# Last block's score path split into an early and a late part, with its own PSUM places for the score words and the aggregate

A Trainium2 kernel in raw Bass, reviewed for correctness before it was run.

## The reference

~~~python
import numpy as np
import jax
import jax.numpy as jnp
def _softmax(x, axis=-1):
    return jax.nn.softmax(x, axis=axis)
def _gelu(x):
    return jax.nn.gelu(x, approximate=True)
def _silu(x):
    return jax.nn.silu(x)
def _sigmoid(x):
    return jax.nn.sigmoid(x)
def _layernorm(x, axis=-1, eps=1e-05):
    m = jnp.mean(x, axis=axis, keepdims=True)
    v = jnp.var(x, axis=axis, keepdims=True)
    return (x - m) / jnp.sqrt(v + eps)
def _scatter_add(tgt, idx, src, axis=0):
    return tgt.at[idx].add(src)
def _segment_sum(src, seg, n):
    return jax.ops.segment_sum(src, seg, n)
kernel_name = 'mk_gnn_preln_d1_gnn_r8_42dbf4'
def setup_inputs(seed: int=0):
    np.random.seed(seed)
    _w = jnp.asarray
    def _rec_inputs():
        import jax
        import jax.numpy as jnp
        _gk = jax.random.key(seed)
        x = -0.0003713 + 1 * jax.random.normal(jax.random.fold_in(_gk, 1), (12500, 128), jnp.float32)
        src = jax.random.randint(jax.random.fold_in(_gk, 2), (200000,), 0, 12500, jnp.int32)
        dst = jax.random.randint(jax.random.fold_in(_gk, 3), (200000,), 0, 12500, jnp.int32)
        _o = jnp.argsort(dst, stable=True)
        src = src[_o]
        dst = dst[_o]
        edge_weight = jax.random.uniform(jax.random.fold_in(_gk, 12), (200000,), jnp.float32, 0.0, 0.999999)
        return (x, src, dst, edge_weight)
    x, src, dst, edge_weight = _rec_inputs()
    def _L0_gnn_setup():
        import jax
        import jax.numpy as jnp
        import numpy as np
        N = 12500
        D = 128
        M = 200000
        TOPK = 16
        DECAY_LAMBDA = 1.0
        key = jax.random.key(seed)
        ks = jax.random.split(key, 7)
        scale = 1.0 / np.sqrt(D)
        return {'node_feats': jax.random.normal(ks[0], (N, D), jnp.float32), 'edge_index': jax.random.randint(ks[1], (2, M), 0, N, dtype=jnp.int64), 'edge_dt': jax.random.uniform(ks[2], (M,), jnp.float32), 'W_self': jax.random.normal(ks[3], (D, D), jnp.float32) * scale, 'W_msg': jax.random.normal(ks[4], (D, D), jnp.float32) * scale, 'W_Q': jax.random.normal(ks[5], (D, D), jnp.float32) * scale, 'W_K': jax.random.normal(ks[6], (D, D), jnp.float32) * scale}
    _L0_gnn_all = _L0_gnn_setup()
    _L0_gnn_in = {k: v for k, v in _L0_gnn_all.items() if k in ('W_self', 'W_msg', 'W_Q', 'W_K')}
    del _L0_gnn_all
    return {'x': x, 'src': src, 'dst': dst, 'edge_weight': edge_weight, 'L0_gnn_W_self': _L0_gnn_in['W_self'], 'L0_gnn_W_msg': _L0_gnn_in['W_msg'], 'L0_gnn_W_Q': _L0_gnn_in['W_Q'], 'L0_gnn_W_K': _L0_gnn_in['W_K']}
def reference(x, src, dst, edge_weight, L0_gnn_W_self, L0_gnn_W_msg, L0_gnn_W_Q, L0_gnn_W_K):
    import jax
    import jax.numpy as jnp
    def _L0_gnn_ref(node_feats, edge_index, edge_dt, W_self, W_msg, W_Q, W_K):
        import jax
        import jax.numpy as jnp
        import numpy as np
        N = 12500
        D = 128
        M = 200000
        TOPK = 16
        DECAY_LAMBDA = 1.0
        n, d = node_feats.shape
        src, dst = (edge_index[0], edge_index[1])
        Qv = node_feats @ W_Q.T
        Ku = node_feats @ W_K.T
        score = jnp.einsum('md,md->m', Qv[dst], Ku[src]) * (1.0 / np.sqrt(d))
        score = score * jnp.exp(-DECAY_LAMBDA * edge_dt)
        order = jnp.lexsort((-score, dst))
        dst_s = dst[order]
        src_s = src[order]
        score_s = score[order]
        seg_start = jnp.searchsorted(dst_s, dst_s, side='left')
        rank = jnp.arange(dst_s.shape[0]) - seg_start
        keep = rank < TOPK
        neg_inf = jnp.float32(-jnp.inf)
        score_m = jnp.where(keep, score_s, neg_inf)
        seg_max = jax.ops.segment_max(score_m, dst_s, num_segments=n, indices_are_sorted=True)
        w = jnp.where(keep, jnp.exp(score_m - seg_max[dst_s]), 0.0)
        denom = jax.ops.segment_sum(w, dst_s, num_segments=n, indices_are_sorted=True)
        alpha = w / jnp.where(denom[dst_s] > 0, denom[dst_s], 1.0)
        msgs = node_feats[src_s] @ W_msg.T
        agg = jax.ops.segment_sum(alpha[:, None] * msgs, dst_s, num_segments=n, indices_are_sorted=True)
        return jax.nn.relu(node_feats @ W_self.T + agg)
    edge_index = jnp.stack([src, dst])
    h = jnp.maximum(_layernorm(x, axis=-1), 0.0)
    x = x + _L0_gnn_ref(h, edge_index, edge_weight, L0_gnn_W_self, L0_gnn_W_msg, L0_gnn_W_Q, L0_gnn_W_K)
    return x
_drawn_inputs = setup_inputs
def setup_inputs(seed=0):
    import zlib
    import numpy as np
    out = dict(_drawn_inputs(seed))
    spreads = {}
    factors = {}
    for name, (base, spread) in spreads.items():
        noise = np.random.default_rng([zlib.crc32(name.encode()), seed]).standard_normal(out[name].shape)
        drawn = base * np.exp(spread * noise) if base else spread * noise
        out[name] = jnp.asarray(drawn.astype(out[name].dtype))
    for name, factor in factors.items():
        out[name] = (out[name] * factor).astype(out[name].dtype)
    return out
~~~

## The kernel before

This version passed the check below.

Parts that the change does not touch are left out, as marked.

~~~python
import itertools
import concourse.bass as bass
from concourse import mybir
from contextlib import ExitStack
class Line:
    def __init__(self, sem, names):
        self.sem, self.names = sem, names
        self.done = 0
    def mark(self, ins, b, name):
        at = b * len(self.names) + self.names.index(name)
        assert at == self.done, (b, name, self.done)
        self.done += 1
        ins.then_inc(self.sem, 1)
    def at(self, b, name):
        return b * len(self.names) + self.names.index(name) + 1
    def wait(self, eng, b, name):
        if b >= 0:
            eng.wait_ge(self.sem, self.at(b, name))
def gnn_kernel(nc, x, src, dst, ew, w_self, w_msg, w_q, w_k, out):
    f32, i32, bf16, i16 = mybir.dt.float32, mybir.dt.int32, mybir.dt.bfloat16, mybir.dt.int16
    ALU, ACT, AX = mybir.AluOpType, mybir.ActivationFunctionType, mybir.AxisListType
    N, D, M = 12500, 128, 200000
    NB, B = 125, 100
    T, TP, SLOT = 18, 18, 48
    DW = 3 * SLOT + 2
    CAP = T * 128
    RUN = 1600
    NR = M // RUN
    CUT = 400
    MP = M + CAP
    ROWS = 98
    SCALE = 1.0 / D ** 0.5
    NEG = -3.0e38
    TAKEN = -3.4e38
    LEAST = -2.0e38
    TINY = 1.0e-30
    EPS = 1e-5
    GG = [4, 4, 4, 2, 4]
    GQ = [4, 4, 4, 4, 2]
    OC = [0, 6, 12, 18]
    RED = [8, 10]
    GP = [5, 5, 4, 4]
    SURE = 16
    AHEAD = 8
    CH = [16, 16, 16, 16, 16, 18]
    NCH = len(CH)
    C0 = [sum(CH[:c]) for c in range(NCH + 1)]
    RAW = 4
    NE = 7
    NI = 6
    LEAD_AT = 79
    LEAD_LESS = 34
    NM = 3
    PIECE = 4
    LEAD = 5
    CP = [1, 1, 1, 1, 1, 5]
    OWN = 14
    EVERY = 4
    FROM = 19
    BYSP = 22
    BYACT = -(-(128 - EVERY * BYSP) // EVERY)
    HEAD = 4
    H = nc.dram_tensor("H_table", [N, D], f32, kind="Internal").ap()
    D16 = nc.dram_tensor("D16_table", [1, MP], i16, kind="Internal").ap()
    SRC = nc.dram_tensor("SRC_table", [1, MP], i32, kind="Internal").ap()
    META = nc.dram_tensor("META_table", [4, MP], f32, kind="Internal").ap()
    ctx = ExitStack()
    with ctx:
        def sb(name, shape, dt=f32):
            return ctx.enter_context(nc.sbuf_tensor(name, shape, dt))
        def pb(name):
            return ctx.enter_context(nc.psum_tensor(name, [128, 512], f32))
        def sem(name):
            return ctx.enter_context(nc.semaphore(name))
# ... lines 75 to 83 left out
        A = sb("A", [128, 128])
        WsT = sb("WsT", [128, 128])
        WmT = sb("WmT", [128, 128])
        zc = sb("zc", [128, 1])
        epsc = sb("epsc", [128, 1])
        X = sb("X", [128, ROWS, 128])
# ... lines 90 to 102 left out
        Z = sb("Z", [128, 2 * T * 128])
# ... lines 104 to 123 left out
        MR = [sb(f"MR{q}", [128, 128]) for q in range(NM)]
# ... lines 125 to 134 left out
        P = X[:, 26 + 2 * T:26 + 3 * T, :].rearrange("p t d -> p (t d)")
        junk = X[:, 26 + 3 * T:26 + 4 * T, :].rearrange("p t d -> p (t d)")
        OT = [sb(f"OT{q}", [128, T, 128], bf16) for q in range(3)]
        O = [sb(f"O{q}", [128, T * 128], bf16) for q in range(3)]
# ... lines 139 to 143 left out
        XL = X[0:NR, 73:98, :].rearrange("p r d -> p (r d)")
# ... lines 145 to 158 left out
        DEG = sb("DEG", [128, B])
        CNT = sb("CNT", [128, B])
        pen = sb("pen", [128, SLOT])
        Sm = sb("Sm", [128, SLOT])
        S2 = sb("S2", [128, SLOT])
        over = sb("over", [128, SLOT])
        v8 = sb("v8", [128, 16])
        neg = sb("neg", [128, 1])
        ex = sb("ex", [128, SLOT])
        wk = sb("wk", [128, SLOT])
        den = sb("den", [128, 1])
        rden = sb("rden", [128, 1])
        V = sb("V", [128, 2])
        Vr = sb("Vr", [128, 2])
        V3 = sb("V3", [128, 3, 2], bf16)
        we = sb("we", [128, TP, 2])
        rd = sb("rd", [128, 2])
        Us = sb("Us", [128, 128])
        Os = sb("Os", [128, 128])
        ob = [sb(f"ob{q}", [128, 128]) for q in range(2)]
        def weighted(b):
            return P if b < B - 1 else junk
        hot = X[:, 16, 0:B]
        hrow = X[0:1, 17:21, :].rearrange("p a b -> p (a b)")
# ... lines 183 to 185 left out
        FM = sb("FM", [128, 4])
        fidx = sb("fidx", [128, 1], i32)
        fdl = sb("fdl", [128, 1])
        fs = sb("fs", [128, 2])
        tie = sb("tie", [128, 4])
        FE, FOT, FO, GF, DG, FW, FP, UA, EQ, KP, CU = (X[:, k, :] for k in range(11))
        C1, C2 = X[:, 12:14, :].rearrange("p a b -> p (a b)"), X[:, 14:16, :].rearrange("p a b -> p (a b)")
        FC = 16 + 128
        pAW = pb("pAW")
        pA, pW = pAW[:, 0:128], pAW[:, 128:128 + 6 * T].rearrange("p (t i v) -> p t i v", i=3, v=2)
        pBC = pb("pBC")
        pB, pC = pBC[:, 0:128], pBC[:, 128:256]
        pG = [pb(f"pG{g}") for g in range(3)]
        pS = pb("pS")
        pHM, pL = pS[:, 160:160 + TP], pS[:, 192:192 + TP]
        pU = pb("pU")
        pO = pU[:, 128:256]
        pM = pU[:, 256:384]
        pT = pb("pT")
        def gx(g):
            return pG[g][:, :] if g < 3 else pS[:, 256:512] if g == 3 else pT[:, :]
        s_x = [sem(f"s_x{c}") for c in range(NCH)]
        s_w = sem("s_w")
        s_dst = sem("s_dst")
        s_src = sem("s_src")
        s_ew = sem("s_ew")
        s_io = sem("s_io")
        s_v = sem("s_v")
        s_a = sem("s_a")
        s_p = sem("s_p")
        s_run = sem("s_run")
        s_ht = sem("s_ht")
        s_mt = sem("s_mt")
        s_ms = sem("s_ms")
        s_md = sem("s_md")
# ... lines 221 to 224 left out
        s_xb = [sem(f"s_xb{q}") for q in range(2)]
        s_st = [sem(f"s_st{q}") for q in range(2)]
        s_g = sem("s_g")
        s_er = sem("s_er")
        s_gp = [sem(f"s_gp{k}") for k in range(AHEAD)]
        s_relay = sem("s_relay")
        s_sc = sem("s_sc")
        s_own = sem("s_own")
        s_row = [sem(f"s_row{q}") for q in range(2)]
        s_fl = sem("s_fl")
        s_fg = sem("s_fg")
        s_tick = sem("s_tick")
        SEL = ["deg", "pen", "Shm", "Sl", "Sm", "m8a", "top", "mr1", "m8b", "thr", "cnt", "Vh", "Vr", "Vm", "Vl"]
        VM = Line(sem("VM"), [f"s{g}" for g in range(5)] + ["r0", "r1", "sd", "sh", "sr", "sm", "sl", "sw", "D"])
        VW = Line(sem("VW"), SEL + ["we", "dx", "ge", "w", "rec"])
        VF = Line(sem("VF"), ["mix", "fin"])
        VA = Line(sem("VA"), ["idx", "dec", "D01"])
        VB = Line(sem("VB"), ["Gr", "Gl"])
        VO = Line(sem("VO"), ["O0", "O1", "O2"])
        PG = Line(sem("PG"), ["Gx0", "Gx1", "Gx2", "Gx3"])
        PX = Line(sem("PX"), ["Gx4"])
        PT = Line(sem("PT"), [f"T{g}" for g in range(5)])
        PM = Line(sem("PM"), ["self", "agg0", "agg1", "agg2", "agg3", "out"])
        PS_ = Line(sem("PSc"), ["Sc"])
        PW = Line(sem("PW"), ["Wx"])
        PA = Line(sem("PA"), ["mT"])
        PB = Line(sem("PB"), ["hT", "G"])
        LP = Line(sem("LP"), ["P2", "P3"])
        AC = Line(sem("AC"), ["cp"])
        AX_ = Line(sem("AX"), ["den"])
        AE = Line(sem("AE"), ["ed"])
        AT = Line(sem("AT"), [f"T{g}" for g in range(5)])
        AU = Line(sem("AU"), ["self", "U"])
        AM = Line(sem("AM"), ["P0", "P1", "P2", "P3"])
        AB = Line(sem("AB"), ["hT", "Gh", "Gm"])
# ... lines 260 to 262 left out
        def owned(b):
            return FROM <= b < B and (b - FROM) % EVERY == 0
        def owned_before(b):
            return len([c for c in range(b) if owned(c)])
        def landed(eng, b, t):
            if b >= 0:
                k = t % AHEAD
                if t == OWN and owned(b):
                    n = owned_before(b)
                    eng.wait_ge(s_row[n % 2], 16 * 128 * (n // 2 + 1))
                else:
                    less = owned_before(b) if k == OWN % AHEAD else 0
                    eng.wait_ge(s_gp[k], 16 * ((1 if k < 2 else 2) * b + t // AHEAD + (0 if k == 1 else 1) - less))
        def share_of(b):
            for k in range(EVERY):
                if owned(b + 1 + EVERY - k):
                    return b + 1 + EVERY - k, k
            return None, 0
        def row_numbers(engine, b, lo, hi):
            return nc.values_load_multi_w_load_instructions(own[owned_before(b) % 2][0:1, lo:hi], engines=[engine], min_val=0, max_val=N - 1,
# ... lines 283 to 287 left out
        class Once:
            def __init__(self, sm, names):
                self.sem, self.names, self.done = sm, names, 0
            def mark(self, ins, name):
# ... lines 292 to 306 left out
        VS = Once(s_v, vn)
# ... lines 308 to 310 left out
        AS = Once(s_a, an + ["A", "WsT", "WmT", f"h{NCH - 1}", "rsqrt0", "raw0", "rsqrt1", "zero2", "raw1"]
                  + [f"{k}{b}" for b in range(2, RAW) for k in ("rsqrt", "raw")])
        PS = Once(s_p, ["src0", "smp", "last", "rb", "A", "WsT", "WmT"])
        IO = Once(s_io, ["iota", "pidx", "boff", "boffp", "thr", "eid", "cmask"])
# ... lines 315 to 324 left out
        RUNS = [(0, 112), (112, NR)]
        R_ = slice(0, NB)
# ... lines 327 to 333 left out
        def fetch(e, v):
            for k in (0, 1, 3):
                last = e.dma_start(FM[:, k:k + 1], META[k, bass.ds(v["e0"], 128)].rearrange("(p a) -> p a", a=1),
                                   allow_slow_non_contiguous=True).then_inc(s_fl, 16)
            return last
        SCORES = [
# ... lines 340 to 357 left out
        BEST = [
# ... lines 359 to 363 left out
        MIX = [
# ... lines 365 to 377 left out
        HEAVY = [
# ... lines 379 to 399 left out
        FLAGS = [
# ... lines 401 to 417 left out
        CLOSE = [step("SP", None)]
        def relay(eng, me):
# ... lines 420 to 422 left out
            v = {}
            def held(sm, value):
                eng.wait_ge(sm, value)
                eng.sem_inc(s_tick, 1)
            def walk(steps):
# ... lines 428 to 473 left out
        def _(eng):
            eng.dma_start(ms[:, :], src[0:T * 128].rearrange("(t e) -> t e", e=128)).then_inc(s_ms, 16)
            for p, q in RUNS:
                eng.dma_start(rawi[p:q, 1:], dst2[p:q, :]).then_inc(s_dst, 16)
            eng.dma_start(rawi[1:NR, 0:1], dst2[0:NR - 1, RUN - 1:RUN], allow_slow_non_contiguous=True).then_inc(s_dst, 16)
            def pieces(c):
                return [(0, 112, r, min(r + PIECE, C0[c + 1])) for r in range(C0[c], C0[c + 1], PIECE)] + [(112, 127, C0[c], C0[c + 1])]
# ... lines 481 to 498 left out
            def spread(b):
                q = b % 2
                VO.wait(eng, b - 2, "O2")
                eng.dma_start(dB[q][:, :], D16[0:1, bass.ds(begins.pop(b), CAP)].to_broadcast([128, CAP])).then_inc(s_db[q], 16)
            def load_h(b):
                q = b % 2
                PB.wait(eng, b - 2, "hT")
                eng.dma_start(hb[q][0:NB, :], H[b * NB:(b + 1) * NB, :]).then_inc(s_hb[q], 16)
            def take_h(b):
# ... lines 508 to 513 left out
            def load_x(b):
                q = b % 2
                VF.wait(eng, b - 2, "fin")
                eng.dma_start(xb[q][0:NB, :], x[b * NB:(b + 1) * NB, :]).then_inc(s_xb[q], 16)
            def store(b):
                VF.wait(eng, b, "fin")
                eng.dma_start(out[b * NB:(b + 1) * NB, :], ob[b % 2][0:NB, :]).then_inc(s_st[b % 2], 16)
            VS.wait(eng, "cp")
# ... lines 522 to 562 left out
            def own_numbers(b):
# ... lines 564 to 566 left out
                if n >= 2:
                    AU.wait(eng, b - 2 * EVERY - 3, "U")
                r = first_edge(mybir.EngineType.SP, b)
                eng.dma_start(own[n % 2][:, :], SRC[0:1, bass.ds(r + OWN * 128, 128)]).then_inc(s_own, 16)
            def own_rows(b, k):
                if k == 0:
                    PM.wait(eng, b - NE, "agg3")
                    AC.wait(eng, b - NE, "cp")
                    eng.wait_ge(s_own, 16 * (owned_before(b) + 1))
                lo, hi = BYSP * k, min(BYSP * (k + 1), 128)
# ... lines 577 to 603 left out
        def _(eng):
# ... lines 605 to 613 left out
            def gather(b, t, signal):
                q = b % NE
                return eng.indirect_dma_start(
                    out=Et[q][:, t * 128:(t + 1) * 128], out_offset=None, in_=x if b < RAW else H,
                    in_offset=bass.IndirectOffsetOnAxis(ap=idx[b % NI][:, t:t + 1], axis=0)).then_inc(signal, 16)
            total = eng.alloc_register("total")
            eng.reg_mov(total, 0)
# ... lines 621 to 625 left out
            def in_step(b, t):
                lead = max(0, LEAD_AT - b * LEAD_LESS // 10)
                a, u = divmod(b * SURE + t - lead, SURE)
                if u == 6:
                    AU.wait(eng, a - 3, "U")
            n = None
            for b in range(B):
                VA.wait(eng, b, "idx")
                in_step(b, 1)
                PM.wait(eng, b - NE, "agg3")
                if b == 2:
                    AS.wait(eng, "zero1")
                if b == RAW:
                    eng.wait_ge(s_ht, 16 * nht)
                    AS.wait(eng, "zero2")
                AC.wait(eng, b - NE, "cp")
                if b > 0:
                    for t in range(SURE, T):
# ... lines 644 to 679 left out
        def _(eng):
# ... lines 681 to 743 left out
            def norms(c):
# ... lines 745 to 755 left out
                VS.mark(eng.tensor_scalar(rows, rows, 0.0, None, ALU.max), f"h{c}")
            def run(*parts):
                parts = list(parts)
                while parts:
                    parts = [p for p in parts if next(p, "end") != "end"]
            R = slice(0, NB)
# ... lines 762 to 823 left out
            def rest_of_g(b):
                AB.wait(eng, b, "Gh")
                VB.wait(eng, b - 1, "Gl")
                yield VB.mark(eng.tensor_tensor(Gr[R, :], pB[R, :], G3[b % 2][R, 0, :], ALU.subtract), b, "Gr")
                AB.wait(eng, b, "Gm")
                yield VB.mark(eng.tensor_tensor(G3[b % 2][R, 2, :], Gr[R, :], G3[b % 2][R, 1, :], ALU.subtract), b, "Gl")
            def nodes_of(b):
                q = b % 2
# ... lines 832 to 836 left out
            def finish(b):
                q = b % 2
                PM.wait(eng, b, "out")
                eng.wait_ge(s_xb[q], 16 * (b // 2 + 1))
                if b >= 2:
                    eng.wait_ge(s_st[q], 16 * (b // 2))
                VW.wait(eng, b, "rec")
                yield VF.mark(eng.scalar_tensor_tensor(ob[q][R, :], pM[R, :], rd[R, q:q + 1], Os[R, :], ALU.mult, ALU.add), b, "mix")
                VF.wait(eng, b, "mix")
                yield VF.mark(eng.scalar_tensor_tensor(ob[q][R, :], ob[q][R, :], 0.0, xb[q][R, :], ALU.max, ALU.add), b, "fin")
            def scores(b):
                if b < RAW:
                    AS.wait(eng, f"raw{b}")
                for g in range(5):
                    if g == 0:
                        eng.wait_ge(s_er, b + 1)
                    for t in range(max(g0[g], 0 if b == 0 else 2), min(g0[g] + GG[g], SURE)):
                        if t != 1:
                            landed(eng, b, t)
                    if g < 4:
                        PG.wait(eng, b, f"Gx{g}")
                    else:
                        PX.wait(eng, b, "Gx4")
                    c0, n = g0[g] * 128, GG[g] * 128
                    if g == 3:
                        PS_.wait(eng, b - 1, "Sc")
                    yield VM.mark(eng.tensor_tensor(junk[:, c0:c0 + n], Et[b % NE][:, c0:c0 + n], gx(g)[:, 0:n], ALU.mult), b, f"s{g}")
                t = 0
                for k in range(2):
                    n = RED[k]
                    VM.wait(eng, b, "s1" if k == 0 else "s4")
                    yield VM.mark(eng.tensor_reduce(s[:, t:t + n], junk[:, t * 128:(t + n) * 128].rearrange("p (t d) -> p t d", d=128),
                                                    AX.X, ALU.add), b, f"r{k}")
                    t += n
            def split_scores(b):
                sv = sd[b % 2]
                VM.wait(eng, b, "r1")
                yield VM.mark(eng.tensor_tensor(sv[:, :], s[:, :], dec_[b % NI][:, :], ALU.mult), b, "sd")
                VM.wait(eng, b, "sd")
                yield VM.mark(eng.tensor_copy(s2[:, :, 1], sv[:, :]), b, "sh")
                VM.wait(eng, b, "sh")
                yield VM.mark(eng.tensor_tensor(sr[:, :], sv[:, :], s2[:, :, 1], ALU.subtract), b, "sr")
                VM.wait(eng, b, "sr")
                yield VM.mark(eng.tensor_copy(s2[:, :, 0], sr[:, :]), b, "sm")
                VM.wait(eng, b, "sm")
                yield VM.mark(eng.tensor_tensor(pL, sr[:, :], s2[:, :, 0], ALU.subtract), b, "sl")
                yield VM.mark(eng.tensor_copy(pHM, s2w), b, "sw")
            def spread_scores(b):
                PS_.wait(eng, b - 1, "Sc")
                VM.wait(eng, b, "sw")
                eng.tensor_tensor(DmW[:, :, 0:SLOT], D01[b % NI][:, :, :],
                                  pHM.unsqueeze(2).to_broadcast([128, T, SLOT]), ALU.mult)
                yield
                yield VM.mark(eng.tensor_tensor(Dm[:, :, 2 * SLOT:3 * SLOT], D01[b % NI][:, :, :],
                                                pL.unsqueeze(2).to_broadcast([128, T, SLOT]), ALU.mult), b, "D")
            def choose(b):
                def sel(name, ins):
                    VW.mark(ins, b, name)
                def after(name):
                    VW.wait(eng, b, name)
                PS_.wait(eng, b, "Sc")
                yield sel("deg", eng.tensor_copy(DEG[R, b:b + 1], pS[R, 3 * SLOT:3 * SLOT + 1]))
                after("deg")
                yield sel("pen", eng.tensor_scalar(pen[R, :], iota[R, 0:SLOT], DEG[R, b:b + 1], NEG, ALU.is_ge, ALU.mult))
                after("pen")
                yield sel("Shm", eng.tensor_reduce(S2[R, :], pS[R, 0:2 * SLOT].rearrange("p (j i) -> p j i", i=2), AX.X, ALU.add))
                after("Shm")
                yield sel("Sl", eng.tensor_tensor(over[R, :], pS[R, 2 * SLOT:3 * SLOT], S2[R, :], ALU.add))
                after("Sl")
                yield sel("Sm", eng.tensor_tensor(Sm[R, :], over[R, :], pen[R, :], ALU.add))
                after("Sm")
                yield sel("m8a", eng.max(v8[R, 0:8], Sm[R, :]))
# ... lines 909 to 913 left out
                after("m8b")
                yield sel("thr", eng.tensor_scalar(V[R, 1:2], v8[R, 15:16], LEAST, TINY, ALU.max, ALU.subtract))
                after("thr")
                yield sel("cnt", eng.tensor_scalar(over[R, :], Sm[R, :], V[R, 1:2], 0.0, ALU.is_ge, ALU.add,
                                                   accum_out=CNT[R, b:b + 1]))
                after("thr")
                yield sel("Vh", eng.tensor_copy(V3[R, 0, :], V[R, :]))
                after("Vh")
                yield sel("Vr", eng.tensor_tensor(Vr[R, :], V[R, :], V3[R, 0, :], ALU.subtract))
                after("Vr")
                yield sel("Vm", eng.tensor_copy(V3[R, 1, :], Vr[R, :]))
                after("Vm")
                yield sel("Vl", eng.tensor_tensor(V3[R, 2, :], Vr[R, :], V3[R, 1, :], ALU.subtract))
            def weights(b):
                eng.wait_ge(PW.sem, PW.at(b, "Wx"))
                yield VW.mark(eng.tensor_reduce(we[:, :, :], pW.rearrange("p t i v -> p t v i"), AX.X, ALU.add), b, "we")
                VW.wait(eng, b, "we")
                yield VW.mark(eng.tensor_tensor(dx[:, :], sd[b % 2][:, :], we[:, :, 0], ALU.add), b, "dx")
                yield VW.mark(eng.tensor_tensor(ge[:, :], sd[b % 2][:, :], we[:, :, 1], ALU.is_ge), b, "ge")
                VW.wait(eng, b, "ge")
                eng.wait_ge(AE.sem, AE.at(b, "ed"))
# ... lines 935 to 937 left out
                yield VW.mark(eng.reciprocal(rd[R, b % 2:b % 2 + 1], den[R, :]), b, "rec")
            def then(*parts):
                for p in parts:
                    yield from p
            def some(b, part):
                return part(b) if 0 <= b < B else iter(())
            raw_var(0)
            raw_norm(0)
            raw_var(1)
            run(nodes_of(0))
            run(nodes_of(1))
            raw_norm(1)
            run(rest_of_g(0))
            run(rest_of_g(1))
            walk, general = relay(eng, "DVE")
            eng.wait_ge(s_ht, 16 * nht)
            for b in range(B + 2):
                picks = some(b - 1, choose)
                if b < B:
                    AC.wait(eng, b - 1, "cp")
                now = then(some(b, scores), some(b, split_scores))
                if b == B - 1:
                    run(itertools.islice(now, 3), picks)
                    run(some(b - 1, weights))
                    run(some(b - 2, finish))
                elif b < B:
                    for _ in range(3):
                        next(now)
                run(now, picks, some(b + LEAD, prep_meta))
                run(some(b, spread_scores))
                later_g = some(b + 2, rest_of_g)
                next(later_g, None)
                if b == B:
                    eng.sem_inc(s_relay, 1)
                    walk(FLAGS[:2])
                if b != B - 1:
                    run(some(b - 1, weights))
                if b == B:
                    c = b - 1
                    VW.wait(eng, c, "w")
                    for g in (2, 3):
                        for t in range(p0[g], p0[g] + GP[g]):
                            last = eng.tensor_scalar(weighted(c)[:, t * 128:t * 128 + NB], OT[c % 3][:, t, 0:NB], w[:, t:t + 1], None, ALU.mult)
                        LP.mark(last, 0, f"P{g}")
                    run(some(b - 2, finish))
                    walk(FLAGS[2:])
                elif b != B - 1:
                    run(some(b - 2, finish))
                run(later_g)
                run(some(b + 2, nodes_of))
                if b + 2 in range(2, RAW):
                    raw_var(b + 2)
# ... lines 990 to 992 left out
        def _(eng):
# ... lines 994 to 998 left out
            eng.wait_ge(s_src, 32)
            AS.mark(eng.activation(srcf, srci, ACT.Copy), "srcf")
            AS.wait(eng, "srcf")
            put(0, srcf)
            VS.wait(eng, "rawd")
            AS.mark(eng.activation(dst16[:, :], rawd[:, 1:], ACT.Copy), "d16")
            AS.wait(eng, "d16")
            eng.wait_ge(s_ew, 32)
# ... lines 1007 to 1049 left out
            def raw_apply(b):
                f = 1 if b else 0
                VS.wait(eng, f"rnmr{b}")
                for t in range(f, T):
                    rows = Et[b][:, t * 128:(t + 1) * 128]
                    last = eng.activation(rows, rows, ACT.Relu, bias=rnmr[:, b, t:t + 1], scale=rrstd[:, b, t:t + 1])
                AS.mark(last, f"raw{b}")
            def turn(b):
                PM.wait(eng, b - 5, "out")
                eng.wait_ge(PB.sem, PB.at(b, "hT"))
                AB.mark(eng.activation(hT[b % 5][:, 0:NB], pC[:, 0:NB], ACT.Copy), b, "hT")
            def split(b):
                q = b % 2
                eng.wait_ge(PB.sem, PB.at(b, "G"))
                PG.wait(eng, b - 2, "Gx3")
                PX.wait(eng, b - 2, "Gx4")
                AB.mark(eng.activation(G3[q][0:NB, 0, :], pB[0:NB, :], ACT.Copy), b, "Gh")
            def split_rest(b):
                VB.wait(eng, b, "Gr")
                AB.mark(eng.activation(G3[b % 2][0:NB, 1, :], Gr[0:NB, :], ACT.Copy), b, "Gm")
            def turned_nodes(b, g):
                eng.wait_ge(PT.sem, PT.at(b, f"T{g}"))
                AT.mark(eng.activation(OT[b % 3][:, q0[g]:q0[g] + GQ[g], :].rearrange("p t n -> p (t n)"),
                                       pT[:, 0:GQ[g] * 128], ACT.Copy), b, f"T{g}")
            def share(b):
                if b > 2:
                    VM.wait(eng, b - 1, "s4")
                else:
                    for t in range(SURE - AHEAD, SURE):
                        landed(eng, b - 1, t)
                    eng.wait_ge(s_er, b)
                PM.wait(eng, b - NE, "agg3")
                at = nc.values_load(cprow[0:1, b:b + 1], engines=[mybir.EngineType.Activation], min_val=0, max_val=(T - 1) * 128,
                                    skip_runtime_bounds_check_because="a difference of two row numbers, clamped to (T - 1) * 128")
                AC.mark(eng.activation(Et[b % NE][:, 0:128], Et[(b - 1) % NE][:, bass.ds(at, 128)], ACT.Copy), b - 1, "cp")
            VS.wait(eng, "cp")
            def mixed(b):
                PM.wait(eng, b, "agg3")
                AU.mark(eng.activation(Os[0:NB, :], pO[0:NB, :], ACT.Copy), b, "self")
                AU.mark(eng.activation(Us[:, 0:NB], pU[:, 0:NB], ACT.Copy), b, "U")
            def best(b):
                eng.wait_ge(VW.sem, VW.at(b, "m8b"))
                AX_.mark(eng.activation(ex[0:NB, 0:16], v8[0:NB, :], ACT.Exp, bias=V[0:NB, 0:1], accum_out=den[0:NB, :]), b, "den")
            def above(b):
                eng.wait_ge(VW.sem, VW.at(b, "dx"))
                AE.mark(eng.activation(ed[:, :], dx[:, :], ACT.Exp), b, "ed")
            def shares_of(c, g):
                for t in range(p0[g], p0[g] + GP[g]):
                    last = eng.activation(weighted(c)[:, t * 128:t * 128 + NB], OT[c % 3][:, t, 0:NB], ACT.Copy, scale=w[:, t:t + 1])
                AM.mark(last, c, f"P{g}")
            raw_root(0)
            raw_apply(0)
            raw_root(1)
            turn(0)
            split(0)
# ... lines 1105 to 1117 left out
            for b in range(B + 2):
                c = b - 1
                own_b, k = share_of(b)
                if own_b is not None:
# ... lines 1122 to 1125 left out
                    rows = row_numbers(mybir.EngineType.Activation, own_b, lo, hi)
                    early = HEAD if k else 0
                    fetch_rows(eng, own_b, lo, rows[0:early])
                if 0 <= b - 2 < B:
# ... lines 1130 to 1132 left out
                if own_b is not None:
                    if k == 0:
                        PM.wait(eng, own_b - NE, "agg3")
                    fetch_rows(eng, own_b, lo + early, rows[early:])
                if b + 1 < B:
# ... lines 1138 to 1152 left out
                if 0 <= c < B:
                    above(c)
                    VW.wait(eng, c, "w")
                    if c < B - 1:
                        PM.wait(eng, c - 1, "agg3")
                for g in range(4):
                    if 0 <= c < B and (c < B - 1 or g < 2):
# ... lines 1160 to 1168 left out
        def _(eng):
# ... lines 1170 to 1182 left out
            def prep_a(b):
                q = b % NM
                eng.wait_ge(s_mr[q], 48 * (b // NM + 1))
                VA.wait(eng, b - 1, "D01")
                PA.mark(eng.transpose(pA, MR[q][:, :], ident[:, :]), b, "mT")
            def turn(b):
                q = b % 2
                eng.wait_ge(s_hb[q], 16 * (b // 2 + 2))
                VB.wait(eng, b - 1, "Gr")
                PB.mark(eng.transpose(pC[:, 0:NB], hb[q][0:NB, :], ident[0:NB, 0:NB]), b, "hT")
            def project(b):
                AB.wait(eng, b, "hT")
                PB.mark(eng.matmul(pB[0:NB, :], lhsT=hT[b % 5][:, 0:NB], rhs=A[:, :], start=True, stop=True), b, "G")
            def expand(b, g):
                for k in range(GG[g]):
                    t = g0[g] + k
                    for i in range(3):
                        last = eng.matmul(gx(g)[:, k * 128:(k + 1) * 128], lhsT=O[b % 3][0:NB, t * 128:(t + 1) * 128],
                                          rhs=G3[b % 2][0:NB, i, :], start=(i == 0), stop=(i == 2))
                return last
            def turn_nodes(b, g):
                if g == 0:
                    VM.wait(eng, b - 1, "s4")
                else:
                    AT.wait(eng, b, f"T{g - 1}")
                for k in range(GQ[g]):
                    t = q0[g] + k
                    last = eng.matmul(pT[:, k * 128:(k + 1) * 128], lhsT=O[b % 3][0:NB, t * 128:(t + 1) * 128],
                                      rhs=identb[0:NB, :], start=True, stop=True)
                PT.mark(last, b, f"T{g}")
            def output(d):
                AU.wait(eng, d, "U")
                PM.mark(eng.matmul(pM[0:NB, :], lhsT=Us[:, 0:NB], rhs=WmT[:, :], start=True, stop=True), d, "out")
            def gather_weights(b):
                VW.wait(eng, b, "Vl")
                VW.wait(eng, b - 1, "we")
                for t in range(T):
                    last = eng.matmul(pW[:, t, :, :].rearrange("p i v -> p (i v)"), lhsT=O[b % 3][0:NB, t * 128:(t + 1) * 128],
                                      rhs=V3[0:NB, :, :].rearrange("p i v -> p (i v)"), start=True, stop=True)
                PW.mark(last, b, "Wx")
            def aggregate(d):
                VF.wait(eng, d - 1, "fin")
                PM.mark(eng.matmul(pO[0:NB, :], lhsT=hT[d % 5][:, 0:NB], rhs=WsT[:, :], start=True, stop=True), d, "self")
                for k, g in enumerate((0, 1, 2, 3) if d < B - 1 else (2, 0, 3, 1)):
                    if d < B - 1 or g < 2:
                        AM.wait(eng, d, f"P{g}")
                    else:
                        LP.wait(eng, 0, f"P{g}")
                    for t in range(p0[g], p0[g] + GP[g]):
                        last = eng.matmul(pU[:, 0:NB], lhsT=Et[d % NE][:, t * 128:(t + 1) * 128], rhs=weighted(d)[:, t * 128:t * 128 + NB],
                                          start=(k == 0 and t == p0[g]), stop=(k == 3 and t == p0[g] + GP[g] - 1))
                    PM.mark(last, d, f"agg{k}")
            def scatter_scores(b):
                VM.wait(eng, b, "D")
                for t in range(T):
                    last = eng.matmul(pS[:, 0:3 * SLOT + 1], lhsT=OT[b % 3][:, t, :], rhs=Dm[:, t, 0:3 * SLOT + 1], start=(t == 0), stop=(t == T - 1))
                PS_.mark(last, b, "Sc")
            VA.wait(eng, 0, "idx")
            for b in range(LEAD):
                prep_a(b)
            eng.wait_ge(s_w, 64)
            PS.mark(eng.matmul(pB, lhsT=wts[:, 0, :], rhs=wts[:, 1, :], start=True, stop=True), "A")
            PS.mark(eng.transpose(pG[2][:, 0:128], wts[:, 2, :], ident[:, :]), "WsT")
            PS.mark(eng.transpose(pT[:, 0:128], wts[:, 3, :], ident[:, :]), "WmT")
            AS.wait(eng, "WmT")
            VS.wait(eng, "rbf")
            for b in range(2):
                turn(b)
                project(b)
            VO.wait(eng, 0, "O2")
            VB.wait(eng, 0, "Gl")
# ... lines 1254 to 1261 left out
            for b in range(B + 2):
# ... lines 1263 to 1269 left out
                    PG.mark(expand(b + 1, 0), b + 1, "Gx0")
                if b + 2 < B:
                    project(b + 2)
                if b + 1 < B:
                    turn_nodes(b + 1, 1)
                    PG.mark(expand(b + 1, 1), b + 1, "Gx1")
                if d >= 0:
                    output(d)
                if b + 1 < B:
                    turn_nodes(b + 1, 2)
                    PG.mark(expand(b + 1, 2), b + 1, "Gx2")
                    turn_nodes(b + 1, 3)
                if 0 <= c < B:
                    gather_weights(c)
                if b == B - 1:
                    aggregate(c)
                if b + 1 < B:
                    turn_nodes(b + 1, 4)
                if b < B:
                    VM.wait(eng, b, "D")
                    if b + 1 < B:
                        PG.mark(expand(b + 1, 3), b + 1, "Gx3")
                    scatter_scores(b)
                if b + LEAD + 1 < B:
                    VW.wait(eng, c, "we")
                    prep_a(b + LEAD + 1)
                if b + 1 < B:
                    AT.wait(eng, b + 1, "T4")
                    PX.mark(expand(b + 1, 4), b + 1, "Gx4")
                if b == B:
                    walk(FLAGS)
                if 0 <= c < B and b != B - 1:
                    aggregate(c)
            general()
_INS = ["x", "src", "dst", "edge_weight", "L0_gnn_W_self", "L0_gnn_W_msg", "L0_gnn_W_Q", "L0_gnn_W_K"]
def kernel(**inputs):
    import numpy as _np
    import concourse.bacc as _bacc
    from concourse import mybir as _mybir
# ... lines 1309 to 1311 left out
    for name in _INS:
        a = _np.ascontiguousarray(inputs[name])
        arrays[f"in_{name}"] = a
        args.append(nc.dram_tensor(f"in_{name}", a.shape, _mybir.dt.from_np(a.dtype), kind="ExternalInput").ap())
    args.append(nc.dram_tensor("out_0", (12500, 128), _mybir.dt.float32, kind="ExternalOutput").ap())
    gnn_kernel(nc, *args)
    r = _run(nc, [arrays], core_ids=[0])
    return _np.asarray(r.results[0]["out_0"])
~~~

## The change

The last block has no following block to hide its latency, so its scores are processed in two parts. The first 12 tiles are reduced, split and spread while later products are still to come, and TensorE starts scattering them before the other 6 are ready. The late tiles keep their score words in `pBC`, so VectorE stays out of the bank TensorE is filling. The last aggregate goes to `pG[0]`, so it need not wait for the previous block's finish, and block 98's aggregate is cut in two around the last scatter.

~~~diff
--- before.py
+++ after.py
@@ -53,8 +53,9 @@
     NM = 3
     PIECE = 4
     LEAD = 5
     CP = [1, 1, 1, 1, 1, 5]
+    EARLY = 12
     OWN = 14
     EVERY = 4
     FROM = 19
     BYSP = 22
@@ -197,12 +198,15 @@
         pB, pC = pBC[:, 0:128], pBC[:, 128:256]
         pG = [pb(f"pG{g}") for g in range(3)]
         pS = pb("pS")
         pHM, pL = pS[:, 160:160 + TP], pS[:, 192:192 + TP]
+        pHM9, pL9 = pBC[:, 256:256 + TP], pBC[:, 288:288 + TP]
         pU = pb("pU")
         pO = pU[:, 128:256]
         pM = pU[:, 256:384]
         pT = pb("pT")
+        def sums(d):
+            return pU if d < B - 1 else pG[0]
         def gx(g):
             return pG[g][:, :] if g < 3 else pS[:, 256:512] if g == 3 else pT[:, :]
         s_x = [sem(f"s_x{c}") for c in range(NCH)]
         s_w = sem("s_w")
@@ -236,8 +240,9 @@
         s_tick = sem("s_tick")
         SEL = ["deg", "pen", "Shm", "Sl", "Sm", "m8a", "top", "mr1", "m8b", "thr", "cnt", "Vh", "Vr", "Vm", "Vl"]
         VM = Line(sem("VM"), [f"s{g}" for g in range(5)] + ["r0", "r1", "sd", "sh", "sr", "sm", "sl", "sw", "D"])
         VW = Line(sem("VW"), SEL + ["we", "dx", "ge", "w", "rec"])
+        VE = Line(sem("VE"), ["r", "sd", "sh", "sr", "sm", "sl", "sw", "D"])
         VF = Line(sem("VF"), ["mix", "fin"])
         VA = Line(sem("VA"), ["idx", "dec", "D01"])
         VB = Line(sem("VB"), ["Gr", "Gl"])
         VO = Line(sem("VO"), ["O0", "O1", "O2"])
@@ -860,8 +865,10 @@
                     c0, n = g0[g] * 128, GG[g] * 128
                     if g == 3:
                         PS_.wait(eng, b - 1, "Sc")
                     yield VM.mark(eng.tensor_tensor(junk[:, c0:c0 + n], Et[b % NE][:, c0:c0 + n], gx(g)[:, 0:n], ALU.mult), b, f"s{g}")
+                if b == B - 1:
+                    return
                 t = 0
                 for k in range(2):
                     n = RED[k]
                     VM.wait(eng, b, "s1" if k == 0 else "s4")
@@ -888,8 +895,58 @@
                                   pHM.unsqueeze(2).to_broadcast([128, T, SLOT]), ALU.mult)
                 yield
                 yield VM.mark(eng.tensor_tensor(Dm[:, :, 2 * SLOT:3 * SLOT], D01[b % NI][:, :, :],
                                                 pL.unsqueeze(2).to_broadcast([128, T, SLOT]), ALU.mult), b, "D")
+            def last_early(b):
+                a = slice(0, EARLY)
+                sv = sd[b % 2]
+                VM.wait(eng, b, "s2")
+                yield VE.mark(eng.tensor_reduce(s[:, a], junk[:, 0:EARLY * 128].rearrange("p (t d) -> p t d", d=128), AX.X, ALU.add), 0, "r")
+                VE.wait(eng, 0, "r")
+                yield VE.mark(eng.tensor_tensor(sv[:, a], s[:, a], dec_[b % NI][:, a], ALU.mult), 0, "sd")
+                VE.wait(eng, 0, "sd")
+                yield VE.mark(eng.tensor_copy(s2[:, a, 1], sv[:, a]), 0, "sh")
+                VE.wait(eng, 0, "sh")
+                yield VE.mark(eng.tensor_tensor(sr[:, a], sv[:, a], s2[:, a, 1], ALU.subtract), 0, "sr")
+                VE.wait(eng, 0, "sr")
+                yield VE.mark(eng.tensor_copy(s2[:, a, 0], sr[:, a]), 0, "sm")
+                VE.wait(eng, 0, "sm")
+                yield VE.mark(eng.tensor_tensor(pL[:, a], sr[:, a], s2[:, a, 0], ALU.subtract), 0, "sl")
+                yield VE.mark(eng.tensor_copy(pHM[:, a], s2w[:, a]), 0, "sw")
+                PS_.wait(eng, b - 1, "Sc")
+                VE.wait(eng, 0, "sw")
+                eng.tensor_tensor(DmW[:, a, 0:SLOT], D01[b % NI][:, a, :],
+                                  pHM[:, a].unsqueeze(2).to_broadcast([128, EARLY, SLOT]), ALU.mult)
+                yield
+                yield VE.mark(eng.tensor_tensor(Dm[:, a, 2 * SLOT:3 * SLOT], D01[b % NI][:, a, :],
+                                                pL[:, a].unsqueeze(2).to_broadcast([128, EARLY, SLOT]), ALU.mult), 0, "D")
+            def last_late(b):
+                z = slice(EARLY, T)
+                n = T - EARLY
+                sv = sd[b % 2]
+                t = EARLY
+                for k, m in enumerate((2, 4)):
+                    VM.wait(eng, b, "s4")
+                    yield VM.mark(eng.tensor_reduce(s[:, t:t + m], junk[:, t * 128:(t + m) * 128].rearrange("p (t d) -> p t d", d=128),
+                                                    AX.X, ALU.add), b, f"r{k}")
+                    t += m
+                VM.wait(eng, b, "r1")
+                yield VM.mark(eng.tensor_tensor(sv[:, z], s[:, z], dec_[b % NI][:, z], ALU.mult), b, "sd")
+                VM.wait(eng, b, "sd")
+                yield VM.mark(eng.tensor_copy(s2[:, z, 1], sv[:, z]), b, "sh")
+                VM.wait(eng, b, "sh")
+                yield VM.mark(eng.tensor_tensor(sr[:, z], sv[:, z], s2[:, z, 1], ALU.subtract), b, "sr")
+                VM.wait(eng, b, "sr")
+                yield VM.mark(eng.tensor_copy(s2[:, z, 0], sr[:, z]), b, "sm")
+                VM.wait(eng, b, "sm")
+                yield VM.mark(eng.tensor_tensor(pL9[:, z], sr[:, z], s2[:, z, 0], ALU.subtract), b, "sl")
+                yield VM.mark(eng.tensor_copy(pHM9[:, z], s2w[:, z]), b, "sw")
+                VM.wait(eng, b, "sw")
+                eng.tensor_tensor(DmW[:, z, 0:SLOT], D01[b % NI][:, z, :],
+                                  pHM9[:, z].unsqueeze(2).to_broadcast([128, n, SLOT]), ALU.mult)
+                yield
+                yield VM.mark(eng.tensor_tensor(Dm[:, z, 2 * SLOT:3 * SLOT], D01[b % NI][:, z, :],
+                                                pL9[:, z].unsqueeze(2).to_broadcast([128, n, SLOT]), ALU.mult), b, "D")
             def choose(b):
                 def sel(name, ins):
                     VW.mark(ins, b, name)
                 def after(name):
@@ -954,18 +1011,21 @@
             for b in range(B + 2):
                 picks = some(b - 1, choose)
                 if b < B:
                     AC.wait(eng, b - 1, "cp")
-                now = then(some(b, scores), some(b, split_scores))
+                now = then(some(b, scores), some(b, split_scores if b < B - 1 else last_late))
                 if b == B - 1:
-                    run(itertools.islice(now, 3), picks)
+                    run(picks)
                     run(some(b - 1, weights))
                     run(some(b - 2, finish))
+                    run(itertools.islice(now, 3))
+                    run(last_early(b))
                 elif b < B:
                     for _ in range(3):
                         next(now)
                 run(now, picks, some(b + LEAD, prep_meta))
-                run(some(b, spread_scores))
+                if b < B - 1:
+                    run(some(b, spread_scores))
                 later_g = some(b + 2, rest_of_g)
                 next(later_g, None)
                 if b == B:
                     eng.sem_inc(s_relay, 1)
@@ -1084,10 +1144,12 @@
                 AC.mark(eng.activation(Et[b % NE][:, 0:128], Et[(b - 1) % NE][:, bass.ds(at, 128)], ACT.Copy), b - 1, "cp")
             VS.wait(eng, "cp")
             def mixed(b):
                 PM.wait(eng, b, "agg3")
-                AU.mark(eng.activation(Os[0:NB, :], pO[0:NB, :], ACT.Copy), b, "self")
-                AU.mark(eng.activation(Us[:, 0:NB], pU[:, 0:NB], ACT.Copy), b, "U")
+                if b == B - 1:
+                    VF.wait(eng, b - 1, "fin")
+                AU.mark(eng.activation(Os[0:NB, :], sums(b)[0:NB, 128:256], ACT.Copy), b, "self")
+                AU.mark(eng.activation(Us[:, 0:NB], sums(b)[:, 0:NB], ACT.Copy), b, "U")
             def best(b):
                 eng.wait_ge(VW.sem, VW.at(b, "m8b"))
                 AX_.mark(eng.activation(ex[0:NB, 0:16], v8[0:NB, :], ACT.Exp, bias=V[0:NB, 0:1], accum_out=den[0:NB, :]), b, "den")
             def above(b):
@@ -1219,23 +1281,31 @@
                 for t in range(T):
                     last = eng.matmul(pW[:, t, :, :].rearrange("p i v -> p (i v)"), lhsT=O[b % 3][0:NB, t * 128:(t + 1) * 128],
                                       rhs=V3[0:NB, :, :].rearrange("p i v -> p (i v)"), start=True, stop=True)
                 PW.mark(last, b, "Wx")
-            def aggregate(d):
-                VF.wait(eng, d - 1, "fin")
-                PM.mark(eng.matmul(pO[0:NB, :], lhsT=hT[d % 5][:, 0:NB], rhs=WsT[:, :], start=True, stop=True), d, "self")
-                for k, g in enumerate((0, 1, 2, 3) if d < B - 1 else (2, 0, 3, 1)):
+            def aggregate(d, part=slice(0, 4)):
+                if part.start == 0:
+                    if d < B - 1:
+                        VF.wait(eng, d - 1, "fin")
+                    else:
+                        VM.wait(eng, d, "s4")
+                    PM.mark(eng.matmul(sums(d)[0:NB, 128:256], lhsT=hT[d % 5][:, 0:NB], rhs=WsT[:, :], start=True, stop=True), d, "self")
+                for k, g in list(enumerate((0, 1, 2, 3) if d < B - 1 else (2, 0, 3, 1)))[part]:
                     if d < B - 1 or g < 2:
                         AM.wait(eng, d, f"P{g}")
                     else:
                         LP.wait(eng, 0, f"P{g}")
                     for t in range(p0[g], p0[g] + GP[g]):
-                        last = eng.matmul(pU[:, 0:NB], lhsT=Et[d % NE][:, t * 128:(t + 1) * 128], rhs=weighted(d)[:, t * 128:t * 128 + NB],
+                        last = eng.matmul(sums(d)[:, 0:NB], lhsT=Et[d % NE][:, t * 128:(t + 1) * 128], rhs=weighted(d)[:, t * 128:t * 128 + NB],
                                           start=(k == 0 and t == p0[g]), stop=(k == 3 and t == p0[g] + GP[g] - 1))
                     PM.mark(last, d, f"agg{k}")
             def scatter_scores(b):
-                VM.wait(eng, b, "D")
+                if b == B - 1:
+                    VE.wait(eng, 0, "D")
+                    VM.wait(eng, b, "s3")
                 for t in range(T):
+                    if t == (0 if b < B - 1 else EARLY):
+                        VM.wait(eng, b, "D")
                     last = eng.matmul(pS[:, 0:3 * SLOT + 1], lhsT=OT[b % 3][:, t, :], rhs=Dm[:, t, 0:3 * SLOT + 1], start=(t == 0), stop=(t == T - 1))
                 PS_.mark(last, b, "Sc")
             VA.wait(eng, 0, "idx")
             for b in range(LEAD):
@@ -1281,16 +1351,18 @@
                     turn_nodes(b + 1, 3)
                 if 0 <= c < B:
                     gather_weights(c)
                 if b == B - 1:
-                    aggregate(c)
+                    aggregate(c, slice(0, 2))
                 if b + 1 < B:
                     turn_nodes(b + 1, 4)
                 if b < B:
-                    VM.wait(eng, b, "D")
                     if b + 1 < B:
+                        VM.wait(eng, b, "D")
                         PG.mark(expand(b + 1, 3), b + 1, "Gx3")
                     scatter_scores(b)
+                if b == B - 1:
+                    aggregate(c, slice(2, 4))
                 if b + LEAD + 1 < B:
                     VW.wait(eng, c, "we")
                     prep_a(b + LEAD + 1)
                 if b + 1 < B:
~~~

## The check

The check is the build for the chip, then a run in the instruction-level simulator with its race detector on. The run must end, and the outputs must be finite and agree with the reference within bounds. The ways it can end:

A. it passes
B. a data race: two accesses to the same memory (SBUF, PSUM or DRAM) that nothing orders, a PSUM bank conflict among them
C. a semaphore race: a wait that different increments can meet, or an increment or clear that is not ordered with a wait and can change what the wait sees
D. deadlock or hang: instructions wait on each other for ever, whether the build finds the cycle, the simulator stops, or the run times out
E. NaN or inf turns up in an output or on the way
F. wrong values: finite, but they differ from the reference by more than the check allows
G. a read of memory that was never written or still holds another tile's data, or an access out of bounds
H. the build refuses the kernel: no space, an operand or instruction that the hardware rules do not allow, or a check of the builder such as low-precision accumulation
I. the chip stops the program with an error

## The review, before the run

Only b = 99 and the end of block 98 change. For b < 99 the waits reduce to the old ones: `scatter_scores` waits for `D` at t = 0, and `sums(d)` is `pU`.

**Bank pS (riskiest).** The scatter now starts before block 99's `D`.
- By the PSUM page, two engines must not touch one bank and quadrant together, even at different columns.
- VectorE's uses of `pS` in block 99 are the early `pL`/`pHM` writes, their reads in the two spread ops, and `s3`, which reads `gx(3)`.
- TensorE waits `VE.wait(eng, 0, "D")` (value 8) and `VM.wait(eng, b, "s3")`, which cover all of them.
- `s4` reads `pT`, and the late words use `pBC`. VectorE next returns to `pS` in `choose(99)`, behind `Sc`.
- `expand(99, 3)` ran before `scatter_scores(98)`, so `Sc(98)` orders it before the early writes. `choose(98)` now runs before all of this.

**Bank pBC.** `pHM9` is columns 256..273 and `pL9` is 288..305, clear of `pB` and `pC`. The last TensorE writes and ScalarE reads there belong to block 99's `hT`, `G` and `Gh`. VectorE waited for `AB` `Gm` of 99 in `rest_of_g(99)`, at trip 97. Safe.

**Dm.** Early writes follow `PS_.wait(eng, b - 1, "Sc")`. Late writes touch tiles 12..17 while TensorE reads 0..11. TensorE waits `VM` `D` at t = 12. `OT` is complete because `AT` `T4` of 99 was awaited on trip 98.

**Tile split.** Groups 4+4+4 give 12 tiles by `s2`; `s3` gives 12–13 and `s4` gives 14–17. The late reductions of 2 and 4 tiles match. `sd`, `s`, `sr` and `s2` are filled on disjoint slices, each dependent step after its wait. Per-tile arithmetic is unchanged.

**Line order.** `scores(99)` returns after `s4`; `last_late` marks `r0, r1, sd, sh, sr, sm, sl, sw, D`, the required order. `VE` receives exactly eight marks. `islice(now, 3)` does not consume a fourth item. PM order for 98 stays self, agg0–agg3, then `out` on trip 100.

**Bank pG[0].** `s0(99)` read it; aggregate 99 waits `s4`. `start=True` on the sums clears written-bits but not the data of the self columns, exactly as happened in `pU`. `mixed(99)` reads it after `agg3`.

**Lost wait on `VF` fin(98).** Without it, `Os`, `Us` and `pM` could be overwritten early. The new `VF.wait(eng, b - 1, "fin")` in `mixed` protects `Os`. Fin(98) follows `out(98)`, so `Us` is free. `output(99)` waits `AU` `U` of 99, so `pM` is free too.

**Split aggregate 98.** `pU` sits half summed while the scatter uses another bank. `P` is not reused, since block 99 weights go to `junk`, written only after `w(99)`. `gather_weights(99)` still follows the second half on TensorE, so `Wx(99)` still implies P3(98).

**Deadlock.** VectorE on trip 99 runs choose(98), weights(98), finish(97), s0–s2, early, s3, s4, late. TensorE supplies `out(97)` and `Wx(98)` before it waits for block 99. ScalarE supplies `ed(98)` on trip 99. `mixed(98)` waits for agg3 after the scatter, but nothing in the scatter needs ScalarE's trip 100. `finish(98)` does not need `mixed(99)`. No cycle in the visible code.

**Least trust.** The omitted FLAGS steps. TensorE walks them just before aggregate 99, and VectorE walks `FLAGS[2:]` after finish(98). If they pass a result through `pG[0]`, the new aggregate would collide with that read. Nothing visible places them there, and `pBC`, `pT` and `pS` were also idle. A smaller doubt is a hidden TensorE wait on s0–s2 of block 99 ahead of `gather_weights(98)`, because weights(98) now precede those products.

Shapes, 4-byte PSUM writes and one PSUM input per VectorE op match the old forms.

A 0.86, B 0.06, C 0.01, D 0.03, E 0.005, F 0.015, G 0.01, H 0.01, I 0.00

Forecast: A.

## The result

The version passed the check. It also gave the right result on a Trainium2 chip.

## Which parts matter

Each of these was run through the same check:

- the change without its part at lines 864 to 963 (from `t = 0`) of the kernel before: deadlocked ("DeadlockException: Deadlock detected! / simulate(): machine quiescent with 29 timeline(s) still parked — deadlock: /   core 0 I-16124: parked on SemWait { wait: SyncWait { sync_type: semaphore, id: 152, ant_name: Some("VF"), wait_mode: sem_ge_imm, wait_value: Some(198), wait_reg: None }, receive_overhead_ns: 0 }")
- the change without its part at lines 1236 to 1293 (from `VM.wait(eng, b, "D")`) of the kernel before: passed the check

## Why

The change moves three orderings. Each one is held by printed lines, and the two runs with a part left out show how the parts depend on each other.

**Bank `pS`.** Three users meet here in block 99. The early words are in columns 160–171 and 192–203, `s3` reads columns 256–511, and the scatter writes columns 0–144. Disjoint columns are not enough: the Trainium skill's page PSUM says two engines collide on one bank and quadrant whatever the columns.
- `VE.wait(eng, 0, "D")` waits for 8. `last_early` gives exactly eight marks, the last one after both spread operations have read `pHM` and `pL`.
- `VM.wait(eng, b, "s3")` waits for 99·14 + 4 = 1390. It is needed separately, because VectorE runs `last_early` before `s3`. Without it the scatter could start while `s3` reads `gx(3)` (not run).
- The late words go to `pHM9` and `pL9` in `pBC`. Left in `pS`, they could have been written while TensorE was filling that bank (not run).
- TensorE waits for `VM` `D`, value 1400, at `t == EARLY`, so tiles 12–17 of `Dm` are ready when read.

**Aggregate of block 99.** In `pU` it had to wait for `fin(98)`, which follows the read of `pM`, in the same bank, by `mix(98)`. In `pG[0]` the last printed VectorE read is `s0(99)`, and `VM.wait(eng, d, "s4")` is later than that. The dropped `VF` wait also protected `Os`, so it moved to `mixed`. In the printed code this move is needed. On trip 100 VectorE marks `LP` `P2` and `P3` before it runs `finish(98)`, so `agg3(99)` does not imply that `mix(98)` has read `Os`. Without the new `VF.wait(eng, b - 1, "fin")`, ScalarE could overwrite `Os` early, and TensorE could then overwrite `pM` (not run).

**Aggregate of block 98 in halves.** The slice is taken after `enumerate`, so the second half has k = 2 and 3 and sets no `start`. Slicing first would restart k at 0 and set `start=True` in mid-sum, which would lose the first half; here the assertion in `Line.mark` would stop the build, since `agg0` would be marked a second time (not run). The `PM` marks stay in order, since only `PS_` is marked between the halves.

**The runs.** Without the VectorE part at lines 864 to 963, nothing marks `VE`. TensorE parks in `scatter_scores(99)` at `VE.wait(eng, 0, "D")`, which stands before its matmuls, so `Sc(99)` never comes. On trip 100 VectorE reaches `choose(99)`, which waits for `Sc(99)`, before `finish(98)`. Hence `VF` never reaches 198, which is `fin` of block 98: 98·2 + 2. Of the printed waits for that value, `store(98)` fits. The one in `mixed(99)` stands behind `agg3(99)` in code order. The tool does not name the engine. By the hunk's count the `spread_scores` guard is at line 967, outside the range, so `VM` `D` of 99 would be missing too.

Without the TensorE part at lines 1236 to 1293 the kernel passes. The scatter then waits for `VM` `D` of 99, which `last_late` marks after all early work. That part also holds the halving of block 98's aggregate. So the split score path and the `pG[0]` aggregate work without the early scatter and the halving. The early scatter depends on the split score path, not the reverse.

Not settled: no run removes only the `s3` wait or only the new `VF` wait. The `FLAGS` steps are left out, so that they do not disturb `pG[0]` rests on the passing run.

## On a chip

The Trainium skill's page PSUM says that a collision on a bank and quadrant gives wrong reads or dropped writes as well as an error, and that it needs the two accesses to overlap in time, so one good run shows only the timings it met. Here the version also gave the right result on a Trainium2 chip; that no other timing collides rests on the waits in the code.

## The review in hindsight

The forecast was right. The deciding step was listing every VectorE use of `pS` in block 99 and finding that the pair `VE.wait(eng, 0, "D")` and `VM.wait(eng, b, "s3")` covers all of them that come before `choose(99)`, with the late words moved to `pBC`. The second was asking what the dropped `VF` wait had protected and finding it again in `mixed`.

One thing could be tighter. The review says that `Os`, `Us` and `pM` could be overwritten early without the wait, but does not show that nothing else orders them. `Us` is in fact ordered already, since `agg3(99)` follows `out(98)` on the `PM` line. For `Os` and `pM`, the order on VectorE's trip 100, `LP` marks first and `finish(98)` after, is what makes the new wait needed in the printed code.

The place it trusted least, the omitted `FLAGS` steps, did no harm in the run.

## What to carry to other kernels

When a consumer is allowed to start before its producer has finished, list every use of the consumer's PSUM bank by the other engines, unrelated columns included, and check for each of them which wait orders it before or after the consumer's accesses. When a wait is dropped because one buffer moved, list everything else that the wait ordered and find a new line for each. A wait on a new semaphore line and the marks that feed it must go in together: with the VectorE part left out, this kernel deadlocked, and the parked wait that the tool printed was on `VF`, not on `VE`.
